# A change to a kernel

A Trainium2 kernel in raw Bass. Each change is traced through the code before it is run; then its result is given, and at the end why.

## The inputs

From the reference program:

~~~python
kernel_name = 'mk_adaln_ffn_d2_seqx_r8_b8cb38'
~~~

The reference program's inputs, by name, type and shape:

~~~text
x: float32 [8, 128, 512]
itok_B_3_7: int32 [8]
itok_B_2_6: int32 [8]
L0_cond_weight: float32 [8, 512, 512]
L0_ffn_gate_q: int32 [1792, 512]
L0_ffn_gate_absmax: float32 [14336]
L0_ffn_up_q: int32 [1792, 512]
L0_ffn_up_absmax: float32 [14336]
L0_ffn_down_q: int32 [512, 1792]
L0_ffn_down_absmax: float32 [14336]
L1_cond_W_gate: float32 [1376, 512]
L1_cond_W_up: float32 [1376, 512]
L1_cond_W_down: float32 [512, 1376]
L1_cond_A_gate: float32 [1, 16, 16, 512]
L1_cond_B_gate: float32 [1, 16, 1376, 16]
L1_cond_A_up: float32 [1, 16, 16, 512]
L1_cond_B_up: float32 [1, 16, 1376, 16]
L1_cond_A_down: float32 [1, 16, 16, 1376]
L1_cond_B_down: float32 [1, 16, 512, 16]
L1_ffn_w_gate: float32 [256, 512]
L1_ffn_s_wgate: float32 [256]
L1_ffn_w_up: float32 [256, 512]
L1_ffn_s_wup: float32 [256]
L1_ffn_w_down: float32 [512, 256]
L1_ffn_s_wdown: float32 [512]
L1_ffn_inv_gate: float32 [512]
L1_ffn_inv_up: float32 [512]
L1_ffn_inv_inter: float32 [256]
~~~

## The kernel

This version passes the check below. Parts that the changes do not touch are left out, as marked.

~~~python
from contextlib import ExitStack
import concourse.bass as bass
from concourse import mybir
ALU = mybir.AluOpType
ACT = mybir.ActivationFunctionType
AX_X = mybir.AxisListType.X
F32 = mybir.dt.float32
F32R = mybir.dt.float32r
BF16 = mybir.dt.bfloat16
I32 = mybir.dt.int32
I8 = mybir.dt.int8
P = 128
B, S, H = 8, 128, 512
T = B * S
HK = H // P
HALF = T // 2
# ... lines 17 to 21 left out
I1 = 256
IK = I1 // P
RANK = 16
R2 = 2 * RANK
LSTACK = 3 * R2
GU = HK * 2 * P
DM = MT // 2
DN = DM * P
NG = MT
ND = 2 * HK
HI, LO = 0, 1
QMAX = 127.0
# ... lines 34 to 41 left out
def build(nc, x_t, ids0, ids1, cond_w, nf_gu_q, nf_gu_s, nf_dn_q, nf_dn_s, w1_gu, w1_gu_last, w1_dn,
          lora_a, lora_b, lora_ad, lora_bd, wq_gu, wq_dn, rows, ident, rank_mask, batch_mask, out):
    n_exp0, n_exp1 = cond_w.shape[0], lora_a.shape[0]
    lora_sel = nc.dram_tensor("lora_sel", (R2, FT, B, P), F32, kind="Internal").ap()
    x1_tok = nc.dram_tensor("x1_tok", (B, P, H), F32, kind="Internal").ap()
    with ExitStack() as ctx:
# ... lines 48 to 55 left out
        def sem(name):
            return ctx.enter_context(nc.semaphore(name))
# ... lines 58 to 64 left out
        x_f = at("x_f", r_wide, [P, 4, HK, S], F32)
        cond_f = at("cond_f", r_wide + 2048 * 4, [P, 4, HK, H], F32)
        h_split = at("h_split", r_wide, [P, MT, 2, T], F32R)
        y_split = at("y_split", r_mid, [P, 2, HK, T], F32R)
        x1_split = at("x1_split", r_mid, [P, 2, HK, T], F32R)
        w_split = at("w_split", r_ring, [P, 2, 2, GU], F32R)
        stage = at("stage", r_stage, [P, 2, 2 * GU], F32)
        chunk_q = at("chunk_q", r_stage, [P, RING, GU], I32)
        chunk_f = at("chunk_f", r_stage, [P, RING, GU], F32)
# ... lines 74 to 84 left out
        wd_early = at("wd_early", o_tail + 4096 * 4, [P, 2, 2, H], F32R)
        wd_late = at("wd_late", r_mid, [P, 8, 2, H], F32R)
        wd_last = at("wd_last", o_tail, [P, 2, H], F32R)
        a_raw = at("a_raw", r_mid + 7 * T * 4, [P, B, HK * R2], F32)
        t_sel = at("t_sel", r_lut, [P, 2, T], F32)
        x1_cp = at("x1_cp", r_lut + 2048 * 4, [P, 4, H], F32)
        ad_split = at("ad_split", r_lut + 9 * I1 * 4, [P, 2, FT, B * RANK], F32R)
        ad_raw = at("ad_raw", o_tail + 4096 * 4, [P, B, FT * RANK], F32)
        td_blocks = at("td_blocks", o_tail + 1024 * 4, [P, T], F32)
        wqd_split = at("wqd_split", o_tail + 2048 * 4, [P, 2, IK, H], F32R)
        wqg_split = at("wqg_split", r_ring, [P, 2, HK, 2 * I1], F32R)
        consts = at("consts", r_lut, [P, 9 * I1], F32)
        q_t = at("q_t", r_lut + 2560 * 4, [P, 2, HK, P], F32R)
        qi_t = at("qi_t", r_lut + 4608 * 4, [P, IK, P], F32R)
        x2b = at("x2b", r_xs, [P, H], BF16)
        xsm = at("xsm", r_xs + 256 * 4, [P, 2, H], F32)
        q_b = at("q_b", r_xs + 1280 * 4, [P, 2, H], BF16)
        bd_all = at("bd_all", r_idx, [P, H], F32)
        gu_f = at("gu_f", r_stage + 1024 * 4, [P, 2, I1], F32)
        it_f = at("it_f", r_stage + 1536 * 4, [P, I1], F32)
        it_b = at("it_b", r_stage + 1792 * 4, [P, I1], BF16)
        qi_b = at("qi_b", r_stage + 1920 * 4, [P, I1], BF16)
        x1_res = at("x1_res", r_stage + 2048 * 4, [P, 2, H], F32)
        res = at("res", r_stage + 3072 * 4, [P, 2, H], F32)
# ... lines 109 to 111 left out
        quant = at("quant", region(64), [P, 2, 3], F32)
        quant_i = at("quant_i", region(32), [P, 2, 3], F32)
        batch_of = at("batch_of", region(32), [P, B], F32)
        keep = at("keep", region(32), [P, 2, 2], F32)
        ids_sb = at("ids_sb", region(64), [1, 2 * B], I32)
        ps = ctx.enter_context(nc.psum_tensor("ps", [P, 8, 512], F32))
        ps_b = [ps[:, i, :].bitcast(BF16) for i in range(8)]
        inv_gu = consts[:, 0:2 * H]
        inv_it = consts[:, 1024:1024 + I1]
        s_gu = consts[:, 1280:1280 + 2 * I1]
        s_dn = consts[:, 1792:1792 + H]
        ids_in = sem("ids_in")
        ident_in = sem("ident_in")
        mask_in = sem("mask_in")
        x_in = [sem(f"x_in{i}") for i in range(2)]
        cond_in = [sem(f"cond_in{i}") for i in range(4)]
        nf_in = [sem(f"nf_in{i}") for i in range(RING)]
        ident_done = sem("ident_done")
        pe_y, yhi, ylo = sem("pe_y"), sem("yhi"), sem("ylo")
        r_ready, lines, luts = sem("r_ready"), sem("lines"), sem("luts")
        scaled, split = sem("scaled"), sem("split")
        x1_back_f = sem("x1_back_f")
        pe_gu, pe_dn = sem("pe_gu"), sem("pe_dn")
        silu, hmul, hhi, hsplit = sem("silu"), sem("hmul"), sem("hhi"), sem("hsplit")
        x1add, x1split = sem("x1add"), sem("x1split")
        sel_done = [sem(f"sel_done{i}") for i in range(B)]
        a_in = sem("a_in")
        a_wide_done = sem("a_wide_done")
        pe_t, t_scaled, t_hi, t_lo = sem("pe_t"), sem("t_scaled"), sem("t_hi"), sem("t_lo")
        pe_x1, x1_out = sem("pe_x1"), sem("x1_out")
        x1_stored = [sem(f"x1_stored{i}") for i in range(4)]
        w1_in = [sem(f"w1_in{i}") for i in range(2)]
        w1hi, w1lo, bhi, blo = sem("w1hi"), sem("w1lo"), sem("bhi"), sem("blo")
        pe_f = sem("pe_f")
        fsilu, fmul, fhi, flo = sem("fsilu"), sem("fmul"), sem("fhi"), sem("flo")
        wd_in = [sem(f"wd_in{i}") for i in range(3)]
        wdhi, wdlo = sem("wdhi"), sem("wdlo")
        wq_in = [sem(f"wq_in{i}") for i in range(2)]
        wqhi, wqlo = sem("wqhi"), sem("wqlo")
        rows_in = sem("rows_in")
# ... lines 152 to 158 stand in the diff
        isteps, fsteps, res_done = sem("isteps"), sem("fsteps"), sem("res_done")
        stored = [sem(f"stored{i}") for i in range(2)]
        def wd(f, hl):
            if f < 2:
                return wd_early[:, f, hl, :]
            return wd_late[:, f - 2, hl, :] if f < FT - 1 else wd_last[0:FLAST, hl, :]
        def frows(f):
# ... lines 166 to 172 stand in the diff
        def _(sp):
            def nf_load(q_src, s_src, u, w):
                sp.dma_start(chunk_q[:, u, 0:w], q_src).then_inc(nf_in[u], 16)
                for half in range(2):
                    sp.dma_start(chunk_f[64 * half:64 * half + 64, u, 512:512 + w],
                                 s_src[half:half + 1, :].to_broadcast([64, w])).then_inc(nf_in[u], 16)
            def one(i):
                return bass.ds(i, 1)
            def gu_load(j, c, u):
                w = GU // 2
                cols = slice(c * w, (c + 1) * w)
                if isinstance(j, int):
                    nf_load(nf_gu_q[j, :, cols], nf_gu_s[j, :, cols], u, w)
                else:
                    nf_load(nf_gu_q[one(j), :, cols].rearrange("a p n -> (a p) n"),
                            nf_gu_s[one(j), :, cols].rearrange("a p n -> (a p) n"), u, w)
# ... lines 189 to 197 stand in the diff
                if b == 0:
                    sp.wait_ge(ids_in, 32)
# ... lines 200 to 207 stand in the diff
            for c in range(2):
                sp.wait_ge(scaled, 2 * (c + 1))
                gu_load(2, c, c)
            for c in range(2):
                sp.wait_ge(scaled, 2 * (c + 3))
                gu_load(3, c, 2 + c)
            for b in range(B):
                e = sp.value_load(ids_sb[0:1, B + b:B + b + 1], min_val=0, max_val=n_exp1 - 1)
                sp.dma_start(lora_sel[:, :, b, :], lora_b[one(e)].rearrange("a r (t f) -> (a r) t f", f=P)).then_inc(sel_done[b], 16)
                sp.dma_start(bd_all[RANK * b:RANK * (b + 1), :],
                             lora_bd[one(e)].rearrange("a p n -> (a p) n")).then_inc(bd_in, 16)
            with sp.Fori(2, NG // 2) as i:
                for u in range(RING):
                    sp.wait_ge(scaled, 2 * (RING * i + u - RING + 1))
                    gu_load(2 * i + u // 2, u % 2, u)
            for d in range(ND):
                for c in range(2):
                    g = 2 * (NG + d) + c
                    sp.wait_ge(scaled, 2 * (g - RING + 1))
                    cols = chunk(DN, c)
                    nf_load(nf_dn_q[d, :, cols], nf_dn_s[d, :, cols], g % RING, DN // 2)
# ... lines 229 to 235 left out
                if d == 4:
                    sp.wait_ge(pe_gu, 2 * NG)
# ... lines 238 to 240 left out
            def w1_load(j, slot, w_src, width):
                sp.dma_start(stage[:, slot, 0:HK * 2 * width], w_src).then_inc(w1_in[slot], 16)
                for g in range(3):
                    if width == P:
                        src = lora_sel[:, one(j)] if not isinstance(j, int) else lora_sel[:, j:j + 1]
                        sp.dma_start(stage[R2 * g:R2 * g + R2, slot, GU:2 * GU],
                                     src.rearrange("r a b f -> r (a b f)")).then_inc(w1_in[slot], 16)
                    else:
                        sp.dma_start(stage[R2 * g:R2 * g + R2, slot, GU:GU + B * width].rearrange("r (b f) -> r b f", b=B),
                                     lora_sel[:, FT - 1, :, 0:width]).then_inc(w1_in[slot], 16)
# ... lines 251 to 263 left out
            with sp.Fori(1, (FT - 1) // 2) as i:
# ... lines 265 to 283 left out
            sp.dma_start(consts[:, :], rows.to_broadcast([P, 9 * I1])).then_inc(rows_in, 16)
            sp.wait_ge(wdlo, 4)
            sp.dma_start(stage[:, 1, 0:2 * H].rearrange("p (t n) -> p t n", t=2),
                         w1_dn[8 * P:10 * P, :].rearrange("(t p) n -> p t n", p=P)).then_inc(wd_in[2], 16)
            sp.dma_start(stage[0:FLAST, 1, 2 * H:3 * H], w1_dn[10 * P:, :]).then_inc(wd_in[2], 16)
# ... lines 289 to 291 left out
            sp.dma_start(stage[:, 1, 0:IK * H], wq_dn).then_inc(wq_in[1], 16)
# ... lines 293 to 306 left out
        def _(pool):
            def nf_split(j, slot, n, c):
# ... lines 309 to 312 left out
                scale = chunk_f[:, u, 512:512 + w]
                cols = chunk(n, c)
                pool.wait_ge(luts, LUTS * (g + 1))
                pool.tensor_tensor(whole, code, scale, ALU.mult).then_inc(scaled, 1)
                if c == 0 and (not isinstance(j, int) or j >= 2):
                    if isinstance(j, int) and j >= NG + 2:
                        pool.wait_ge(pe_dn, j - NG - 1)
                    else:
                        pool.wait_ge(pe_gu, 2 * (j - 1))
                pool.tensor_tensor(w_split[:, slot, HI, cols], code, scale, ALU.mult).then_inc(scaled, 1)
                pool.wait_ge(scaled, 2 * (g + 1))
                pool.tensor_tensor(w_split[:, slot, LO, cols], whole, w_split[:, slot, HI, cols].bitcast(F32),
                                   ALU.subtract).then_inc(split, 1)
            def h_lo(j, slot, t):
                n = 2 * j + t
                cols = slice(t * HALF, (t + 1) * HALF)
                hj = h_split[:, j, :, :] if isinstance(j, int) else h_split[:, bass.ds(j, 1), :, :].rearrange("p a h n -> p (a h) n")
                pool.wait_ge(hhi, n + 1)
                pool.tensor_tensor(hj[:, LO, cols], xs[:, slot, cols], hj[:, HI, cols].bitcast(F32),
                                   ALU.subtract).then_inc(hsplit, 1)
            def x1_split_tile(o):
                for t in range(2):
                    cols = slice(t * HALF, (t + 1) * HALF)
                    n = 2 * o + t
                    x1 = xs[:, o % 2, cols] if o < HK - 1 else x1_f[:, o, cols]
                    hi, lo = x1_split[:, HI, o, cols], x1_split[:, LO, o, cols]
                    pool.wait_ge(x1add, n + 1)
                    pool.tensor_scalar(hi, x1, 1.0, 0.0, ALU.mult, ALU.add).then_inc(x1split, 1)
# ... lines 341 to 344 left out
            for j in range(2):
                nf_split(j, j, GU, 0)
                nf_split(j, j, GU, 1)
            with pool.Fori(1, NG // 2) as i:
                for par in range(2):
                    j = 2 * i + par
                    nf_split(j, par, GU, 0)
                    h_lo(j - 2, par, 0)
                    nf_split(j, par, GU, 1)
# ... lines 354 to 367 left out
        def _(act):
            def nf_lines(j, slot, n, c):
                g = 2 * j + c
                first = isinstance(j, int) and g < 1
                w = n // 2
                r = chunk_f[:, 2 * slot + c, 0:w]
                act.wait_ge(r_ready, g + 1)
                def line(dst, coef, free):
                    if free is not None and not first:
                        act.wait_ge(luts, LUTS * (g - 1) + free)
                    act.activation(dst, r, ACT.Copy, scale=coef[0], bias=coef[1]).then_inc(lines, 1)
                if not isinstance(j, int) or g >= 2:
                    act.wait_ge(split, g - 1)
                line(lut_p[:, c, 0:w], P_LINES[0], None)
                line(line_p[:, 0, 0:w], P_LINES[1], 1)
                line(lut_n[:, c, 0:w], N_LINES[0], None)
                line(line_p[:, 1, 0:w], P_LINES[2], 3)
                line(line_n[:, 0, 0:w], N_LINES[1], 4)
                line(line_p[:, 2, 0:w], P_LINES[3], 5)
                line(line_n[:, 1, 0:w], N_LINES[2], 6)
            def h_silu(j, par):
                for t in range(2):
                    n = 2 * j + t
                    act.wait_ge(pe_gu, n + 1)
                    if t == 0 and (not isinstance(j, int) or j >= 2):
                        act.wait_ge(hsplit, 2 * (j - 1))
                    act.activation(xs[:, par, t * HALF:(t + 1) * HALF], ps[:, 4 * par + 2 * t, :],
                                   ACT.Silu).then_inc(silu, 1)
            def copy(dst, src):
                return act.activation(dst, src, ACT.Copy)
            def h_hi(j, par):
                hj = h_split[:, j, :, :] if isinstance(j, int) else \
                    h_split[:, bass.ds(j, 1), :, :].rearrange("p a h n -> p (a h) n")
                for t in range(2):
# ... lines 402 to 414 stand in the diff
                nf_lines(j, j % 2, GU, 0)
                h_silu(j - 2, j % 2)
                nf_lines(j, j % 2, GU, 1)
                h_hi(j - 2, j % 2)
            with act.Fori(2, NG // 2) as i:
                for par in range(2):
                    j = 2 * i + par
                    nf_lines(j, par, GU, 0)
                    h_silu(j - 2, par)
                    nf_lines(j, par, GU, 1)
                    h_hi(j - 2, par)
            for j in range(NG, NG + 2):
                nf_lines(j, j % 2, DN, 0)
                h_silu(j - 2, j % 2)
                nf_lines(j, j % 2, DN, 1)
                h_hi(j - 2, j % 2)
            with act.Fori((NG + 2) // 2, (NG + ND) // 2) as i:
                for par in range(2):
                    nf_lines(2 * i + par, par, DN, 0)
                    nf_lines(2 * i + par, par, DN, 1)
# ... lines 435 to 437 left out
            copy(a_wide[:], a_rep).then_inc(a_wide_done, 1)
            def w1_hi(j, par, width):
# ... lines 440 to 442 left out
                n = HK * 2 * width
                copy(w_split[:, par, HI, 0:n], stage[:, par, 0:n]).then_inc(w1hi, 1)
                if isinstance(j, int) and j < 2:
                    act.wait_ge(pe_dn, ND)
                copy(b_stack[0:LSTACK, par, :, 0:width],
                     stage[0:LSTACK, par, GU:GU + B * width].rearrange("r (b f) -> r b f", b=B)).then_inc(bhi, 1)
            def w1_fill(j, par):
                return 64 * (j // 2 + 1) if isinstance(j, int) else 32 * (j - par) + 64
            def f_silu(j, par, rows_):
                for t in range(2):
# ... lines 453 to 456 left out
                    act.activation(xs[0:rows_, par, t * HALF:(t + 1) * HALF], ps[0:rows_, 4 * par + 2 * t, :],
                                   ACT.Silu).then_inc(fsilu, 1)
            def f_hi(j, par, rows_):
                aj = act_split[0:rows_, j, :, :] if isinstance(j, int) else \
                    act_split[0:rows_, bass.ds(j, 1), :, :].rearrange("p a h n -> p (a h) n")
                for t in range(2):
                    act.wait_ge(fmul, 2 * j + t + 1)
                    cols = slice(t * HALF, (t + 1) * HALF)
                    copy(aj[:, HI, cols], xs[0:rows_, par, cols]).then_inc(fhi, 1)
# ... lines 466 to 469 left out
            for g in range(2):
                for t in range(2):
                    act.activation(t_sel[0:LSTACK, g, t * HALF:(t + 1) * HALF], ps[0:LSTACK, 6 + t, :], ACT.Copy,
                                   scale=mask[0:LSTACK, g:g + 1]).then_inc(t_scaled, 1)
            act.wait_ge(t_scaled, 4)
            copy(t_stack[0:LSTACK].rearrange("r g n -> r (g n)"), t_sel[0:LSTACK].rearrange("r g n -> r (g n)")).then_inc(t_hi, 1)
# ... lines 476 to 483 left out
            copy(ad_split[:, HI].rearrange("p f (b r) -> p b f r", b=B),
                 ad_raw[:].rearrange("p b (f r) -> p b f r", r=RANK)).then_inc(adhi, 1)
            with act.Fori(2, (FT - 1) // 2) as i:
# ... lines 487 to 492 left out
            def wd_hi(f):
# ... lines 494 to 496 left out
                copy(wd(f, HI), stage[0:r, (fill + 1) % 2, (f % 4) * H:(f % 4 + 1) * H]).then_inc(wdhi, 1)
# ... lines 498 to 511 left out
            copy(wqg_split[:, HI].rearrange("p k n -> p (k n)"), stage[:, 0, :]).then_inc(wqhi, 1)
            act.wait_ge(wq_in[1], 16)
            copy(wqd_split[:, HI].rearrange("p k n -> p (k n)"), stage[:, 1, 0:IK * H]).then_inc(wqhi, 1)
            for b in range(1, B + 3):
                if b <= B:
                    act.wait_ge(pe_main, b)
                    if b >= 2:
                        act.wait_ge(qsteps, QS * (b - 1))
                    copy(x2b[:], ps[:, (b - 1) % 2, :]).then_inc(x2b_done, 1)
                if 3 <= b:
                    act.wait_ge(pe_ti, b - 2)
                    if b >= 4:
# ... lines 524 to 535 stand in the diff
        @block.vector
        def _(dve):
            def nf_r(slot, c, w, fill):
                u = 2 * slot + c
                dve.wait_ge(nf_in[u], 48 * fill)
                dve.tensor_scalar(chunk_f[:, u, 0:w], chunk_q[:, u, 0:w], -7.0, None, ALU.add).then_inc(r_ready, 1)
            def nf_lut(j, slot, n, c, n2, fill=None, between=None):
                g = 2 * j + c
                w = n // 2
                p_, n_ = lut_p[:, c, 0:w], lut_n[:, c, 0:w]
                r = chunk_f[:, 2 * slot + c, 0:w]
                dve.wait_ge(lines, LINES * g + 2)
                dve.scalar_tensor_tensor(out=p_, in0=p_, scalar=0.0, in1=line_p[:, 0, 0:w], op0=ALU.max,
                                         op1=ALU.max).then_inc(luts, 1)
                dve.wait_ge(lines, LINES * g + 3)
                dve.scalar_tensor_tensor(out=n_, in0=r, scalar=N_LINES[3][0], in1=n_, op0=ALU.mult,
                                         op1=ALU.min).then_inc(luts, 1)
                if between is not None:
                    h_mul(between, slot, 1)
                for k in range(1, 3):
                    dve.wait_ge(lines, LINES * g + 2 + 2 * k)
                    dve.wait_ge(luts, LUTS * g + 2 * k - 1)
                    dve.tensor_tensor(p_, p_, line_p[:, k, 0:w], ALU.max).then_inc(luts, 1)
                    dve.wait_ge(lines, LINES * g + 3 + 2 * k)
                    dve.wait_ge(luts, LUTS * g + 2 * k)
                    dve.tensor_tensor(n_, n_, line_n[:, k - 1, 0:w], ALU.min).then_inc(luts, 1)
                if n2:
                    nf_r(1 - slot, c, n2 // 2, (j + 1) // 2 + 1 if fill is None else fill)
                dve.wait_ge(luts, LUTS * g + 6)
                dve.scalar_tensor_tensor(out=p_, in0=n_, scalar=0.0, in1=p_, op0=ALU.min, op1=ALU.add).then_inc(luts, 1)
            def h_mul(j, par, t):
                cols = slice(t * HALF, (t + 1) * HALF)
                dve.wait_ge(silu, 2 * j + t + 1)
                dve.tensor_tensor(xs[:, par, cols], xs[:, par, cols], ps[:, 4 * par + 2 * t + 1, :],
                                  ALU.mult).then_inc(hmul, 1)
            def sub(dst, whole, hi):
# ... lines 572 to 585 stand in the diff
                    nf_lut(j, par, GU, 0, GU, i + 1 + par)
                    h_mul(j - 2, par, 0)
                    nf_lut(j, par, GU, 1, GU, i + 1 + par, between=j - 2)
            for j in range(NG - 2, NG + 2):
                n, n2 = GU if j < NG else DN, GU if j + 1 < NG else DN
                nf_lut(j, j % 2, n, 0, n2)
                h_mul(j - 2, j % 2, 0)
                nf_lut(j, j % 2, n, 1, n2, between=j - 2)
            def x1_add(o, par):
                for t in range(2):
                    cols = slice(t * HALF, (t + 1) * HALF)
                    dve.wait_ge(pe_dn, 2 * (o + 1))
                    dve.wait_ge(x_in[par], 16 * (o // 2 + 1))
                    x1 = xs[:, par, cols] if o < HK - 1 else x1_f[:, o, cols]
                    dve.tensor_tensor(x1, xs[:, par, cols], ps[:, 2 * o + t, :], ALU.add).then_inc(x1add, 1)
            for o in range(1, HK):
                more = DN if o < HK - 1 else 0
                nf_lut(NG + 2 * o, 0, DN, 0, DN)
                nf_lut(NG + 2 * o, 0, DN, 1, DN)
                nf_lut(NG + 2 * o + 1, 1, DN, 0, more)
                x1_add(o - 1, (o - 1) % 2)
                nf_lut(NG + 2 * o + 1, 1, DN, 1, more)
            dve.wait_ge(pe_dn, ND - 1)
            for o in range(HK - 1):
                dve.wait_ge(x1split, 4 * (o + 1))
                dve.tensor_tensor(x1_f[:, o, :], x1_split[:, HI, o, :].bitcast(F32), x1_split[:, LO, o, :].bitcast(F32),
                                  ALU.add).then_inc(x1_back_f, 1)
            x1_add(HK - 1, (HK - 1) % 2)
            def w1_lo(j, par, width):
                n = HK * 2 * width
                dve.wait_ge(w1hi, j + 1)
                sub(w_split[:, par, LO, 0:n], stage[:, par, 0:n], w_split[:, par, HI, 0:n]).then_inc(w1lo, 1)
                mid = slice(R2, 2 * R2)
                dve.wait_ge(bhi, j + 1)
                sub(b_stack[mid, par, :, 0:width],
                    stage[mid, par, GU:GU + B * width].rearrange("r (b f) -> r b f", b=B),
                    b_stack[mid, par, :, 0:width]).then_inc(blo, 1)
            def f_mul(j, par, rows_):
                for t in range(2):
                    cols = slice(t * HALF, (t + 1) * HALF)
                    dve.wait_ge(fsilu, 2 * j + t + 1)
                    dve.tensor_tensor(xs[0:rows_, par, cols], xs[0:rows_, par, cols],
                                      ps[0:rows_, 4 * par + 2 * t + 1, :], ALU.mult).then_inc(fmul, 1)
            def f_lo(j, par, rows_):
                aj = act_split[0:rows_, j, :, :] if isinstance(j, int) else \
                    act_split[0:rows_, bass.ds(j, 1), :, :].rearrange("p a h n -> p (a h) n")
                for t in range(2):
                    cols = slice(t * HALF, (t + 1) * HALF)
                    dve.wait_ge(fhi, 2 * j + t + 1)
                    sub(aj[:, LO, cols], xs[0:rows_, par, cols], aj[:, HI, cols]).then_inc(flo, 1)
            w1_lo(0, 0, P)
            w1_lo(1, 1, P)
            for b in range(B):
# ... lines 639 to 641 left out
                dve.tensor_copy(x1_cp[:, b % 4, :], ps[:, 4 + b % 2, :]).then_inc(x1_out, 1)
            dve.wait_ge(t_hi, 1)
            top_ = slice(2 * R2, 3 * R2)
            sub(t_stack[top_].rearrange("r g n -> r (g n)"), t_sel[top_].rearrange("r g n -> r (g n)"),
# ... lines 646 to 651 left out
            sub(ad_split[:, LO].rearrange("p f (b r) -> p b f r", b=B), ad_raw[:].rearrange("p b (f r) -> p b f r", r=RANK),
                ad_split[:, HI].rearrange("p f (b r) -> p b f r", b=B)).then_inc(adlo, 1)
            with dve.Fori(2, (FT - 1) // 2) as i:
# ... lines 655 to 660 left out
            def wd_lo(f):
# ... lines 662 to 664 left out
                sub(wd(f, LO), stage[0:r, (fill + 1) % 2, (f % 4) * H:(f % 4 + 1) * H], wd(f, HI)).then_inc(wdlo, 1)
# ... lines 666 to 677 left out
            dve.wait_ge(pe_td, 1)
            for t in range(2):
                own = batch_of[:, 4 * t:4 * t + 4].rearrange("p (b a) -> p b a", a=1).to_broadcast([P, 4, S])
                dve.tensor_tensor(td_blocks[:, t * HALF:(t + 1) * HALF].rearrange("p (b s) -> p b s", b=4),
                                  ps[:, 4 + t, :].rearrange("p (b s) -> p b s", b=4), own, ALU.mult).then_inc(td_cp, 1)
            dve.wait_ge(wqhi, 1)
            sub(wqg_split[:, LO].rearrange("p k n -> p (k n)"), stage[:, 0, :],
                wqg_split[:, HI].rearrange("p k n -> p (k n)")).then_inc(wqlo, 1)
            dve.wait_ge(wqhi, 2)
# ... lines 687 to 725 stand in the diff
                    if g == 0:
                        dve.wait_ge(gsteps, n0 + 1)
                        dve.engine_nop().then_inc(g_scaled, 1)
                dve.wait_ge(gsteps, n0 + 2)
                dve.wait_ge(g_silu, b + 1)
                dve.tensor_tensor(gu_f[:, 0, :], gu_f[:, 0, :], gu_f[:, 1, :], ALU.mult).then_inc(gsteps, 1)
                dve.wait_ge(gsteps, n0 + 3)
                dve.tensor_scalar(it_b[:], gu_f[:, 0, :], 10.0, -10.0, ALU.min, ALU.max).then_inc(gsteps, 1)
                dve.wait_ge(gsteps, n0 + 4)
                dve.tensor_tensor(it_f[:], it_b[:], inv_it, ALU.mult).then_inc(gsteps, 1)
                dve.wait_ge(gsteps, n0 + 5)
                if b >= 2:
                    dve.wait_ge(res_done, b - 1)
                dve.tensor_reduce(quant_i[:, b % 2, 0:1], it_f[:], AX_X, ALU.max, apply_absolute_value=True).then_inc(gsteps, 1)
                dve.wait_ge(gsteps, n0 + 6)
                dve.tensor_scalar(quant_i[:, b % 2, 1:2], quant_i[:, b % 2, 0:1], 1.0 / QMAX, 1e-8, ALU.mult, ALU.max).then_inc(gsteps, 1)
                dve.wait_ge(gsteps, n0 + 7)
                dve.reciprocal(quant_i[:, b % 2, 2:3], quant_i[:, b % 2, 1:2]).then_inc(gsteps, 1)
                dve.wait_ge(gsteps, n0 + 8)
                dve.tensor_scalar(it_f[:], it_f[:], quant_i[:, b % 2, 2:3], QMAX, ALU.mult, ALU.min).then_inc(gsteps, 1)
                dve.wait_ge(gsteps, n0 + 9)
                dve.tensor_scalar(it_f[:], it_f[:], -QMAX, ROUND, ALU.max, ALU.add).then_inc(isteps, 1)
# ... lines 748 to 751 left out
            def final(b):
# ... lines 753 to 756 left out
                dve.scalar_tensor_tensor(out=res[:, b % 2, :], in0=ps[:, 6, :], scalar=quant_i[:, b % 2, 1:2], in1=s_dn,
                                         op0=ALU.mult, op1=ALU.mult).then_inc(fsteps, 1)
                dve.wait_ge(fsteps, b + 1)
                dve.tensor_tensor(res[:, b % 2, :], res[:, b % 2, :], x1_res[:, b % 2, :], ALU.add).then_inc(res_done, 1)
            dve.wait_ge(rows_in, 16)
            for b in range(1, B + 3):
                if 0 < b <= B:
                    quantise(b - 1)
                if 2 <= b < B + 2:
                    inter(b - 2)
                if 3 <= b:
                    final(b - 3)
# ... lines 769 to 778 stand in the diff
                                c = (2 * k + g) * width
                                mm = pe.matmul(ps[0:width, bank0 + 2 * t + g, :], w[:, hw, c:c + width],
                                               src[:, hx, k, t * HALF:(t + 1) * HALF],
                                               start=(k == 0 and n == 0),
                                               stop=(lora is None and k == HK - 1 and n == 2))
                        if lora is not None:
                            if t == 0 and g == 0:
                                lora_ready()
                            for i in range(B // 2):
                                b = t * B // 2 + i
                                mm = pe.matmul(ps[0:width, bank0 + 2 * t + g, i * S:(i + 1) * S],
                                               b_stack[0:LSTACK, lora, b, 0:width],
# ... lines 791 to 813 stand in the diff
                    nf_unit(2 * i + par, par, True)
            with pe.Fori(0, HK) as o:
                for mh in range(2):
                    d = 2 * o + mh
                    pe.wait_ge(split, 2 * (NG + 1) + 2 * d)
                    if mh == 0:
                        pe.wait_ge(hmul, 2 * NG - 2)
                        pe.wait_ge(hsplit, 2 * (NG - 1))
                    else:
                        pe.wait_ge(hmul, 2 * NG)
                        pe.wait_ge(hsplit, 2 * NG)
                    for t in range(2):
                        bank = bass.ds(2 * o + t, 1)
                        for m in range(DM):
                            for n, (hw, hx) in enumerate(PASSES):
                                mm = pe.matmul(ps[:, bank, :].rearrange("p a n -> p (a n)"),
                                               w_split[:, mh, hw, m * P:(m + 1) * P],
# ... lines 831 to 833 left out
                    mm.then_inc(pe_dn, 1)
# ... lines 835 to 837 left out
            for b in range(B):
                for k in range(HK):
                    mm = pe.matmul(ps[0:LSTACK, 6 + b // 4, (b % 4) * S:(b % 4 + 1) * S],
                                   a_wide[:, b * HK + k, :, :].rearrange("p c r -> p (c r)"),
                                   x1_f[:, k, b * S:(b + 1) * S], start=(k == 0), stop=(k == HK - 1))
            mm.then_inc(pe_t, 1)
            pe.wait_ge(ident_in, 16)
            for b in range(B):
                if b >= 2:
                    pe.wait_ge(x1_out, b - 1)
                for o in range(HK):
                    mm = pe.transpose(ps[:, 4 + b % 2, o * P:(o + 1) * P], x1_f[:, o, b * S:(b + 1) * S], ident_f[:])
                mm.then_inc(pe_x1, 1)
# ... lines 851 to 854 left out
            def ffn_unit(j, par, width, freed):
# ... lines 856 to 859 left out
                if freed:
                    pe.wait_ge(fmul, 2 * (j - 1))
                gate_up(w_split[:, par], x1_split, 4 * par, width, pe_f, lora=par)
# ... lines 863 to 866 left out
            with pe.Fori(1, (FT - 1) // 2) as i:
# ... lines 868 to 870 left out
            def main(b, fs):
                for f in fs:
# ... lines 873 to 876 left out
                    for n, (ha, hw) in enumerate(PASSES):
                        pe.matmul(ps[:, b % 2, :], act_split[0:r, f, ha, b * S:(b + 1) * S], wd(f, hw),
# ... lines 879 to 881 left out
            for f in range(FT):
# ... lines 883 to 885 left out
                for t in range(2):
                    for n, (hw, ha) in enumerate(PASSES):
                        mm = pe.matmul(ps[:, 4 + t, :], ad_split[0:r, hw, f, :],
                                       act_split[0:r, f, ha, t * HALF:(t + 1) * HALF],
                                       start=(f == 0 and n == 0), stop=(f == FT - 1 and n == 2))
            mm.then_inc(pe_td, 1)
            for b in range(B + 3):
# ... lines 893 to 896 left out
                        pe.wait_ge(fmul, 2 * FT)
                    main(b, range(0, 4))
                if 3 <= b:
                    pe.wait_ge(qi_done, b - 2)
                    if b >= 4:
                        pe.wait_ge(qit_cp, b - 3)
                    for k in range(IK):
                        mm = pe.transpose(ps_b[5][:, k * P:(k + 1) * P], qi_b[:, k * P:(k + 1) * P], ident_b[:])
                    mm.then_inc(pe_ti, 1)
# ... lines 906 to 920 stand in the diff
                        pe.wait_ge(td_cp, 2)
                        pe.wait_ge(bd_in, 16 * B)
                    pe.matmul(ps[:, b % 2, :], td_blocks[:, b * S:(b + 1) * S], bd_all[:], start=False,
                              stop=True).then_inc(pe_main, 1)
                if 3 <= b:
                    pe.wait_ge(qit_cp, b - 2)
                    if b >= 4:
                        pe.wait_ge(res_done, b - 3)
                    pe.wait_ge(wqlo, 2)
                    for k in range(IK):
                        for hl in range(2):
                            mm = pe.matmul(ps[:, 6, :], qi_t[:, k, :], wqd_split[:, hl, k, :],
# ... lines 933 to 949 stand in the diff
    from concourse.bass_utils import run_bass_kernel_spmd
    v = {k: np.asarray(a) for k, a in inputs.items()}
    def gate_up_units(gate, up, width):
        parts = [w.reshape(-1, width, HK, P).transpose(0, 3, 2, 1) for w in (gate, up)]
        return np.stack(parts, axis=3).reshape(-1, P, HK * 2 * width)
    def lora_pair(gate, up):
        return np.concatenate([gate, up], axis=-1)
    full = (FT - 1) * P
    scale_parts = [v[n].reshape(MT, P, HK, 2).transpose(0, 3, 2, 1) for n in ("L0_ffn_gate_absmax", "L0_ffn_up_absmax")]
# ... lines 959 to 971 left out
    arrays = {
        "x_t": v["x"].reshape(T, H).T.reshape(HK, P, T),
        "ids0": v["itok_B_3_7"].reshape(1, B),
        "ids1": v["itok_B_2_6"].reshape(1, B),
        "cond_w": v["L0_cond_weight"].transpose(0, 2, 1).reshape(-1, HK, P, H).transpose(0, 2, 1, 3).reshape(-1, P, HK * H),
        "nf_gu_q": gate_up_units(v["L0_ffn_gate_q"], v["L0_ffn_up_q"], P),
        "nf_gu_s": np.stack(scale_parts, axis=3).reshape(MT, 2, GU),
# ... lines 979 to 987 left out
        "wq_gu": np.concatenate([v[n].T.reshape(HK, P, I1).transpose(1, 0, 2) for n in ("L1_ffn_w_gate", "L1_ffn_w_up")],
                                axis=2).reshape(P, HK * 2 * I1),
        "wq_dn": v["L1_ffn_w_down"].T.reshape(IK, P, H).transpose(1, 0, 2).reshape(P, IK * H),
# ... lines 991 to 1002 left out
    aps.append(nc.dram_tensor("out_0", (B, S, H), F32, kind="ExternalOutput").ap())
# ... lines 1004 to 1006 left out
~~~

## The check

Each version is built for the chip and then run in the instruction-level simulator with its race detector on. The run must end, and the outputs must be finite and agree with the reference within bounds. A version can fail by a data race, a semaphore race, a deadlock, NaN or inf, wrong values, a read of memory that it has not written, or a refusal by the build. The simulator fills memory that was never written with NaN and refuses most reads of bytes that still belong to an earlier tile. The race detector takes semaphore waits and drains, with what follows from them, as order. Queue order serves between TensorE's matmuls and transposes, except in the row-tile case below; on another engine it does not order a compute instruction's write after an earlier compute instruction's read, whatever the distance. It also counts as data races, when nothing orders them, two engines on one PSUM bank and 32-partition quadrant, reads included; two matmuls from different row tiles of one tiling mode into one bank and quadrant; and two Pool instructions in which different Q7 cores both read or both write the same 16 partitions, the cores being counted from each operand's start partition. A wait on an engine's compute instruction covers its earlier compute instructions. Most reads of SBUF or PSUM bytes last written under another tensor's name are refused, padding included.

## Change 1, to the kernel above

~~~diff
--- before.py
+++ after.py
@@ -152,7 +152,7 @@
         ad_in, bd_in = sem("ad_in"), sem("bd_in")
         adhi, adlo = sem("adhi"), sem("adlo")
         pe_td, td_cp, pe_main, x2b_done = sem("pe_td"), sem("td_cp"), sem("pe_main"), sem("x2b_done")
-        xm_done, qsteps, pe_tq, qt_cp = sem("xm_done"), sem("qsteps"), sem("pe_tq"), sem("qt_cp")
+        qsteps, pe_tq, qt_cp = sem("qsteps"), sem("pe_tq"), sem("qt_cp")
         pe_g, gsteps, g_scaled, g_silu = sem("pe_g"), sem("gsteps"), sem("g_scaled"), sem("g_silu")
         qi_done, pe_ti, qit_cp, pe_out = sem("qi_done"), sem("pe_ti"), sem("qit_cp"), sem("pe_out")
         x1_back = [sem(f"x1_back{i}") for i in range(2)]
@@ -166,7 +166,7 @@
             return P if f < FT - 1 else FLAST
         def chunk(n, c):
             return slice(c * n // 2, (c + 1) * n // 2)
-        QS = 11
+        QS = 14
         GS = 9
         block = ctx.enter_context(nc.Block())
         @block.sync
@@ -189,9 +189,6 @@
             sp.dma_start(ids_sb[:, 0:B], ids0).then_inc(ids_in, 16)
             sp.dma_start(ids_sb[:, B:], ids1).then_inc(ids_in, 16)
             for b in range(B):
-                if b == 4:
-                    for g in range(2, 4):
-                        gu_load(1, g - 2, g)
                 if b >= 4:
                     sp.wait_ge(pe_y, b - 3)
                 sp.dma_start(x_f[:, b % 4], x_t[:, :, b * S:(b + 1) * S].rearrange("k p s -> p k s")).then_inc(cond_in[b % 4], 16)
@@ -200,8 +197,9 @@
                 e = sp.value_load(ids_sb[0:1, b:b + 1], min_val=0, max_val=n_exp0 - 1)
                 sp.dma_start(cond_f[:, b % 4].rearrange("p k n -> p (k n)"),
                              cond_w[one(e)].rearrange("a p n -> (a p) n")).then_inc(cond_in[b % 4], 16)
-                if b in (1, 2):
-                    gu_load(0, b - 1, b - 1)
+                if b in (0, 1, 4, 5):
+                    g = b if b < 2 else b - 2
+                    gu_load(g // 2, g % 2, g)
             sp.dma_start(ident_f[:], ident).then_inc(ident_in, 16)
             sp.dma_start(mask[0:LSTACK, :], rank_mask).then_inc(mask_in, 16)
             sp.dma_start(batch_of[:], batch_mask).then_inc(mask_in, 16)
@@ -402,13 +400,20 @@
                     cols = slice(t * HALF, (t + 1) * HALF)
                     act.wait_ge(hmul, 2 * j + t + 1)
                     copy(hj[:, HI, cols], xs[:, par, cols]).then_inc(hhi, 1)
-            for i in range(2):
-                nf_lines(i, i, GU, 0)
-                nf_lines(i, i, GU, 1)
-                for b in range(4 * i, 4 * i + 4):
-                    act.wait_ge(pe_y, b + 1)
-                    copy(y_split[:, HI, :, b * S:(b + 1) * S],
-                         ps[:, b, :].rearrange("p (o s) -> p o s", o=HK)).then_inc(yhi, 1)
+            def y_hi(b):
+                act.wait_ge(pe_y, b + 1)
+                copy(y_split[:, HI, :, b * S:(b + 1) * S],
+                     ps[:, b, :].rearrange("p (o s) -> p o s", o=HK)).then_inc(yhi, 1)
+            nf_lines(0, 0, GU, 0)
+            nf_lines(0, 0, GU, 1)
+            for b in range(4):
+                y_hi(b)
+            nf_lines(1, 1, GU, 0)
+            y_hi(4)
+            y_hi(5)
+            nf_lines(1, 1, GU, 1)
+            y_hi(6)
+            y_hi(7)
             act.wait_ge(ident_in, 16)
             copy(ident_b[:], ident_f[:]).then_inc(ident_done, 1)
             for j in range(2, 4):
@@ -524,12 +529,14 @@
                         act.wait_ge(pe_out, b - 3)
                     copy(qi_t[:].rearrange("p k s -> p (k s)"), ps_b[5][:, 0:IK * P]).then_inc(qit_cp, 1)
                 if b <= B:
-                    act.wait_ge(pe_tq, b)
-                    if b >= 2:
-                        act.wait_ge(pe_g, b - 1)
-                    else:
-                        act.wait_ge(pe_td, 1)
-                    copy(q_t[:].rearrange("p g k s -> p (g k s)"), ps_b[3][:, 0:2 * HK * P]).then_inc(qt_cp, 1)
+                    for g in range(2):
+                        act.wait_ge(pe_tq, 2 * b - 1 + g)
+                        if b >= 2:
+                            act.wait_ge(pe_g, 2 * b - 3 + g)
+                        else:
+                            act.wait_ge(pe_td, 1)
+                        copy(q_t[:, g].rearrange("p k s -> p (k s)"),
+                             ps_b[2 + g][:, 0:HK * P]).then_inc(qt_cp, 1)
                 if 2 <= b <= B + 1:
                     act.wait_ge(g_scaled, b - 1)
                     act.activation(gu_f[:, 0, :], gu_f[:, 0, :], ACT.Silu).then_inc(g_silu, 1)
@@ -572,14 +579,25 @@
                 return dve.tensor_tensor(dst, whole, hi.bitcast(F32), ALU.subtract)
             nf_r(0, 0, GU // 2, 1)
             nf_r(0, 1, GU // 2, 1)
-            for i in range(2):
-                nf_lut(i, i, GU, 0, GU)
-                nf_lut(i, i, GU, 1, GU)
-                for b in range(4 * i, 4 * i + 4):
-                    dve.wait_ge(yhi, b + 1)
-                    tok = slice(b * S, (b + 1) * S)
-                    sub(y_split[:, LO, :, tok], ps[:, b, :].rearrange("p (o s) -> p o s", o=HK),
-                        y_split[:, HI, :, tok]).then_inc(ylo, 1)
+            def y_lo(b):
+                dve.wait_ge(yhi, b + 1)
+                tok = slice(b * S, (b + 1) * S)
+                sub(y_split[:, LO, :, tok], ps[:, b, :].rearrange("p (o s) -> p o s", o=HK),
+                    y_split[:, HI, :, tok]).then_inc(ylo, 1)
+            nf_lut(0, 0, GU, 0, 0)
+            nf_lut(0, 0, GU, 1, 0)
+            for b in range(4):
+                y_lo(b)
+            nf_r(1, 0, GU // 2, 1)
+            nf_lut(1, 1, GU, 0, 0)
+            y_lo(4)
+            y_lo(5)
+            nf_r(1, 1, GU // 2, 1)
+            nf_lut(1, 1, GU, 1, 0)
+            y_lo(6)
+            y_lo(7)
+            nf_r(0, 0, GU // 2, 2)
+            nf_r(0, 1, GU // 2, 2)
             with dve.Fori(1, NG // 2 - 1) as i:
                 for par in range(2):
                     j = 2 * i + par
@@ -687,39 +705,34 @@
             sub(wqd_split[:, LO].rearrange("p k n -> p (k n)"), stage[:, 1, 0:IK * H],
                 wqd_split[:, HI].rearrange("p k n -> p (k n)")).then_inc(wqlo, 1)
             def quantise(b):
-                n0 = QS * b
                 dve.wait_ge(x2b_done, b + 1)
                 for g in range(2):
-                    dve.tensor_tensor(xsm[:, g, :], x2b[:], inv_gu[:, g * H:(g + 1) * H], ALU.mult).then_inc(xm_done, 1)
-                for g in range(2):
-                    dve.wait_ge(xm_done, 2 * b + g + 1)
+                    n0 = QS * b + 7 * g
+                    dve.tensor_tensor(xsm[:, g, :], x2b[:], inv_gu[:, g * H:(g + 1) * H], ALU.mult).then_inc(qsteps, 1)
+                    dve.wait_ge(qsteps, n0 + 1)
                     dve.tensor_reduce(quant[:, g, 0:1], xsm[:, g, :], AX_X, ALU.max,
                                       apply_absolute_value=True).then_inc(qsteps, 1)
-                dve.wait_ge(qsteps, n0 + 2)
-                dve.tensor_scalar(quant[:, :, 1], quant[:, :, 0], 1.0 / QMAX, 1e-8, ALU.mult, ALU.max).then_inc(qsteps, 1)
-                dve.wait_ge(qsteps, n0 + 3)
-                dve.reciprocal(quant[:, :, 2], quant[:, :, 1]).then_inc(qsteps, 1)
-                dve.wait_ge(qsteps, n0 + 4)
-                for g in range(2):
-                    dve.tensor_scalar(xsm[:, g, :], xsm[:, g, :], quant[:, g, 2:3], QMAX, ALU.mult, ALU.min).then_inc(qsteps, 1)
-                for g in range(2):
-                    dve.wait_ge(qsteps, n0 + 5 + g)
+                    if b >= 2:
+                        dve.wait_ge(gsteps, GS * (b - 2) + 2)
+                    dve.wait_ge(qsteps, n0 + 2)
+                    scale = keep[:, b % 2, g:g + 1]
+                    dve.tensor_scalar(scale, quant[:, g, 0:1], 1.0 / QMAX, 1e-8, ALU.mult, ALU.max).then_inc(qsteps, 1)
+                    dve.wait_ge(qsteps, n0 + 3)
+                    dve.reciprocal(quant[:, g, 1:2], scale).then_inc(qsteps, 1)
+                    dve.wait_ge(qsteps, n0 + 4)
+                    dve.tensor_scalar(xsm[:, g, :], xsm[:, g, :], quant[:, g, 1:2], QMAX, ALU.mult, ALU.min).then_inc(qsteps, 1)
+                    dve.wait_ge(qsteps, n0 + 5)
                     dve.tensor_scalar(xsm[:, g, :], xsm[:, g, :], -QMAX, ROUND, ALU.max, ALU.add).then_inc(qsteps, 1)
-                if b >= 1:
-                    dve.wait_ge(pe_tq, b)
-                for g in range(2):
-                    dve.wait_ge(qsteps, n0 + 7 + g)
+                    if b >= 1:
+                        dve.wait_ge(pe_tq, 2 * b - 1 + g)
+                    dve.wait_ge(qsteps, n0 + 6)
                     dve.tensor_scalar(q_b[:, g, :], xsm[:, g, :], -ROUND, None, ALU.add).then_inc(qsteps, 1)
-                dve.wait_ge(qsteps, n0 + 10)
-                if b >= 2:
-                    dve.wait_ge(gsteps, GS * (b - 2) + 2)
-                dve.tensor_copy(keep[:, b % 2, :], quant[:, :, 1]).then_inc(qsteps, 1)
             def inter(b):
                 n0 = GS * b
-                dve.wait_ge(pe_g, b + 1)
                 dve.wait_ge(qsteps, QS * (b + 1))
                 for g in range(2):
-                    step = dve.scalar_tensor_tensor(out=gu_f[:, g, :], in0=ps[:, 4, g * I1:(g + 1) * I1],
+                    dve.wait_ge(pe_g, 2 * b + g + 1)
+                    step = dve.scalar_tensor_tensor(out=gu_f[:, g, :], in0=ps[:, 4 + 3 * g, 0:I1],
                                                    scalar=keep[:, b % 2, g:g + 1], in1=s_gu[:, g * I1:(g + 1) * I1],
                                                    op0=ALU.mult, op1=ALU.mult)
                     step.then_inc(gsteps, 1)
@@ -769,10 +782,8 @@
         @block.tensor
         def _(pe):
             PASSES = [(HI, HI), (HI, LO), (LO, HI)]
-            def gate_up(w, src, bank0, width, done, lora=None, second=None):
-                for t in range(2):
-                    if t == 1 and second is not None:
-                        pe.wait_ge(second, B)
+            def gate_up(w, src, bank0, width, done, lora=None, halves=(0, 1)):
+                for t in halves:
                     for g in range(2):
                         for k in range(HK):
                             for n, (hw, hx) in enumerate(PASSES):
@@ -791,23 +802,25 @@
                                                t_stack[0:LSTACK, g, b * S:(b + 1) * S],
                                                start=False, stop=(i == B // 2 - 1))
                     mm.then_inc(done, 1)
-            with pe.Fori(0, B // 4) as i:
+            def y_batches(i):
                 for u in range(4):
                     pe.wait_ge(cond_in[u], 32 * i + 32)
-                    bank = bass.ds(4 * i + u, 1)
                     for o in range(HK):
                         for k in range(HK):
-                            mm = pe.matmul(ps[:, bank, o * S:(o + 1) * S].rearrange("p a n -> p (a n)"),
-                                           cond_f[:, u, k, o * P:(o + 1) * P], x_f[:, u, k, :],
-                                           start=(k == 0), stop=(k == HK - 1))
+                            mm = pe.matmul(ps[:, 4 * i + u, o * S:(o + 1) * S], cond_f[:, u, k, o * P:(o + 1) * P],
+                                           x_f[:, u, k, :], start=(k == 0), stop=(k == HK - 1))
                     mm.then_inc(pe_y, 1)
-            def nf_unit(j, par, freed):
+            def nf_unit(j, par, freed, halves=(0, 1)):
                 pe.wait_ge(split, 2 * (j + 1))
                 if freed:
                     pe.wait_ge(hmul, 2 * (j - 1))
-                gate_up(w_split[:, par], y_split, 4 * par, P, pe_gu, second=ylo if not freed and par == 0 else None)
+                gate_up(w_split[:, par], y_split, 4 * par, P, pe_gu, halves=halves)
+            y_batches(0)
             pe.wait_ge(ylo, B // 2)
-            nf_unit(0, 0, False)
+            nf_unit(0, 0, False, (0,))
+            y_batches(1)
+            pe.wait_ge(ylo, B)
+            nf_unit(0, 0, False, (1,))
             nf_unit(1, 1, False)
             with pe.Fori(1, NG // 2) as i:
                 for par in range(2):
@@ -906,15 +919,15 @@
                 if b < B:
                     main(b, range(4, 9))
                 if 0 < b <= B:
-                    pe.wait_ge(qsteps, QS * b)
                     pe.wait_ge(ident_done, 1)
-                    if b >= 2:
-                        pe.wait_ge(qt_cp, b - 1)
                     for g in range(2):
+                        pe.wait_ge(qsteps, QS * b - 7 * (1 - g))
+                        if b >= 2:
+                            pe.wait_ge(qt_cp, 2 * b - 3 + g)
                         for k in range(HK):
-                            mm = pe.transpose(ps_b[3][:, (g * HK + k) * P:(g * HK + k + 1) * P],
+                            mm = pe.transpose(ps_b[2 + g][:, k * P:(k + 1) * P],
                                               q_b[:, g, k * P:(k + 1) * P], ident_b[:])
-                    mm.then_inc(pe_tq, 1)
+                        mm.then_inc(pe_tq, 1)
                 if b < B:
                     main(b, range(9, FT))
                     if b == 0:
@@ -933,17 +946,17 @@
                                            start=(k == 0 and hl == 0), stop=(k == IK - 1 and hl == 1))
                     mm.then_inc(pe_out, 1)
                 if 0 < b <= B:
-                    pe.wait_ge(qt_cp, b)
                     pe.wait_ge(wqlo, 2)
                     if b >= 2:
                         pe.wait_ge(gsteps, GS * (b - 2) + 2)
                     for g in range(2):
+                        pe.wait_ge(qt_cp, 2 * b - 1 + g)
                         cols = slice(g * I1, (g + 1) * I1)
                         for k in range(HK):
                             for hl in range(2):
-                                mm = pe.matmul(ps[:, 4, cols], q_t[:, g, k, :], wqg_split[:, hl, k, cols],
+                                mm = pe.matmul(ps[:, 4 + 3 * g, 0:I1], q_t[:, g, k, :], wqg_split[:, hl, k, cols],
                                                start=(k == 0 and hl == 0), stop=(k == HK - 1 and hl == 1))
-                    mm.then_inc(pe_g, 1)
+                        mm.then_inc(pe_g, 1)
 def kernel(**inputs):
     import numpy as np
     import concourse.bacc as bacc
~~~

### Trace

**1. The diff, hunk by hunk.**
- Semaphores: `xm_done` goes; `QS` rises from 11 to 14.
- SP: weight loads g=0..3 (slot u=g, `nf_in[g]`) move to after the loads of b=0, 1, 4, 5.
- ACT start: `y_hi(b)` is split out, and batches 4..7 interleave with `nf_lines(1, ...)`.
- ACT late: two `q_t` copies per batch, from banks 2 and 3; `pe_tq`, `pe_g` and `qt_cp` count two per batch.
- DVE start: `y_lo(b)` interleaved, `nf_r` taken out of the first four `nf_lut` calls.
- DVE late: `quantise` runs per g, seven `qsteps` each, and writes `keep` directly; `inter` reads banks 4 and 7.
- PE start: `halves` replaces `second`; `y_batches(0)`, half 0 of unit 0, `y_batches(1)`, half 1.
- PE late: transposes into `ps_b[2 + g]`, gate/up matmuls into `ps[:, 4 + 3 * g, 0:I1]`.

**2. Can the start deadlock?** SP issues b=0, g=0, b=1, g=1, b=2, b=3 with no wait on compute except `ids_in`. It then waits `pe_y` 1, 2, 3, 4 for b=4..7. PE's `y_batches(0)` needs only `cond_in[u]` >= 32 (two DMAs of 16), so `pe_y` reaches 4.
PE then waits `ylo` 4. DVE reaches `y_lo(0..3)` after two `nf_lut` calls, which need g=0 and 1, both already issued. ACT does `nf_lines(0)` twice and then `y_hi(0..3)`.
Half 0 of unit 0 waits `split` 2, which Pool supplies for g=0, 1. `y_batches(1)` waits `cond_in` 64, issued after `pe_y` <= 4. No cycle to this point.

**3. Continuation.** DVE `nf_r(1, 0, GU // 2, 1)` needs `nf_in[2]` 48, issued after b=5's predecessor b=4 (`pe_y` 1). ACT `nf_lines(1, 1, GU, 0)` waits `r_ready` 3, exactly this increment, and `split` 1. Then `y_hi(4)`, `y_hi(5)` feed `y_lo(4)`, `y_lo(5)`. `nf_r(1, 1, ...)` gives `r_ready` 4 for g=3. `y_hi(7)` and `y_lo(7)` give `ylo` 8, which PE awaits for half 1. The order of steps on ACT and DVE matches, so neither waits on something behind the other.

**4. `r_ready` and fills.** Increments: (0,0) 1, (0,1) 2, (1,0) 3, (1,1) 4, then (0,0) and (0,1) with fill 2 give 5 and 6. The loop at i=1 begins with j=2, g=4, which needs 5, and its own `nf_r(1, 0)` uses fill i+1+par = 2. The sequence is intact. With `n2` 0 an `nf_lut` still makes seven `luts` increments.

**5. Does the moved `nf_r(0, c, GU // 2, 2)` overwrite `chunk_f` still being read?** It waits `nf_in[c]` 96, whose DMA follows `scaled` 2 or 4, hence `luts` for g=0 or 1. The binding of Pool's `whole` is left out; if it lies there, its last read increments `split`. DVE has by then waited for the `lines` of g=3, before which ACT did `act.wait_ge(split, g - 1)` = 2. That covers both.

**6. Banks at the start.** Half 0 writes banks 0 and 1 after `ylo` 4, which follows `yhi` 4, so ACT and DVE have left banks 0..3. `y_batches(1)` writes banks 4..7; `y_hi(b)` reads bank b only after `pe_y` b+1, and `y_lo(b)` only after `yhi` b+1. Half 1 (banks 2, 3) and unit 1 (banks 4..7) follow `ylo` 8. `y_split` tokens 0..511 are complete at `ylo` 4. Each unit still adds 2 to `pe_gu`: for unit 0, one per call.

**7. Does `h_split`, over `x_f` and `cond_f`, start too early now that batches are read later?** `h_hi(0)` stands on ACT after `y_hi(7)`, which waited `pe_y` 8. Pool's LO writes wait `hhi`. All input reads are over.

**8. `quantise` counts.** Per g: multiply 1, reduce 2, scale 3, reciprocal 4, scaling 5, rounding 6, `q_b` 7. So g=0 of batch b-1 ends at 14b-7 and g=1 at 14b, equal to PE's `QS * b - 7 * (1 - g)`. For b=1 these are 7 and 14; for b=4, 49 and 56; for b=8, 105 and 112.

**9. Same-engine hazards with `xm_done` gone.** VectorE queue order does not make a read after a write safe, as the Trainium skill's VectorE page says of its DRAIN. Each dependent step waits: n0+1 before the reduce, n0+2 before `scale`, n0+3 before the reciprocal, n0+4 before scaling (also covering the reduce's read of `xsm`), n0+5 and n0+6 after that.
Next batch: could the first multiply overwrite `xsm[:, g]` while the old `q_b` step reads it? DVE waits `x2b_done` b+1, and ACT made that copy after `qsteps` QS*b, so all of the earlier `quantise` is complete. The same chain protects `quant` and `x2b`.

**10. `keep`.** `scale` is written only after `gsteps` GS*(b-2)+2, both reads by `inter(b-2)`. `inter(b)` waits `qsteps` QS*(b+1) before reading. Old column 2 of `quant` has no printed reader left.

**11. Doubled semaphores.** In round b, g: `pe_tq` is 2(b-1)+g+1 = 2b-1+g, ACT's wait. Reuse of `q_t[:, g]` waits `pe_g` 2b-3+g, the previous round's same g. PE reuses bank 2+g at `qt_cp` 2b-3+g, the previous copy of that g. `quantise(b)` rewrites `q_b[:, g]` after `pe_tq` 2b-1+g, round b's transpose. The gate matmul waits `qt_cp` 2b-1+g. `inter(b)` waits `pe_g` 2b+g+1. At b=8: `pe_tq` 15, 16; `qt_cp` 15, 16; `pe_g` for the last `inter(7)` 15, 16. All agree.

**12. Late banks.** Main uses 0 and 1, transposes 2 and 3, gate 4, `qi` 5, output 6, up 7. Earlier holders: `f_silu` reads bank 2, `f_mul` reads bank 7, and PE printed `pe.wait_ge(fmul, 2 * FT)` ahead of main's first range; each `f_mul` waited `fsilu`. Bank 4 is held by the `td_cp` reader, closed by `pe.wait_ge(td_cp, 2)`.
Each round, banks 4 and 7 are rewritten after `gsteps` GS*(b-2)+2, both DVE reads. The omitted lines cannot be checked for another use of bank 2 or 7.

**13. Operands.** A transpose output is 512 bf16, 1 KiB, in one bank; a gate output is 256 fp32. Each bank carries one open group, so `start` clears nothing live; per the Trainium skill's PSUM page `first_mm` clears a whole bank's bits, and separate banks keep g=0 clear of g=1. `inter` has one PSUM tensor input.

**14. Late deadlock.** PE round b gate waits `inter(b-2)`, which waits `pe_g` 2b-2 from round b-1. ACT's `q_t` copies need `pe_tq` of round b and `pe_g` of round b-1, and its silu follows. `quantise(b-1)` needs `pe_main` b, from round b-1. Every dependence goes to an earlier position.

**15. Weighing.** No fault is found. The riskiest new access is the first bank 2 transpose and bank 7 matmul, closed by `pe.wait_ge(fmul, 2 * FT)` and then by `qt_cp` and `gsteps`. The version is forecast to pass, with the omitted lines as the remaining risk.

Verdict before the run: it passes the check (chance of passing: 88 in 100).

### Result

The version passed the check.

## Why change 1 passed

A near version failed with a data race:

~~~text
PsumBankConflict: PSUM bank conflict (core 0): PE WRITE(ps) and the earlier Activation READ(ps) both use PSUM bank 3, partitions 0-31, and nothing orders them: the earlier instruction is Activation instruction #461 and engine PE is only synchronized with Activation instructions through #460.
Prior Instruction I-1955 : ACT Activation wait:S[pe_td]>=1 out=[dt.float32r@q_t_80_set:[[1024, 128], [1, 512]]] in=[dt.bfloat16@ps_set+3072:[[8192, 128], [1, 512]], 0, 1, 0] func=ActivationFunctionType.Copy  update:S[qt_cp]++1
[cut]
~~~

From that version to this one:

~~~diff
--- before.py
+++ after.py
@@ -537,5 +537,5 @@
                             act.wait_ge(pe_td, 1)
                         copy(q_t[:, g].rearrange("p k s -> p (k s)"),
-                             ps_b[3][:, g * HK * P:(g + 1) * HK * P]).then_inc(qt_cp, 1)
+                             ps_b[2 + g][:, 0:HK * P]).then_inc(qt_cp, 1)
                 if 2 <= b <= B + 1:
                     act.wait_ge(g_scaled, b - 1)
@@ -733,5 +733,5 @@
                 for g in range(2):
                     dve.wait_ge(pe_g, 2 * b + g + 1)
-                    step = dve.scalar_tensor_tensor(out=gu_f[:, g, :], in0=ps[:, 4, g * I1:(g + 1) * I1],
+                    step = dve.scalar_tensor_tensor(out=gu_f[:, g, :], in0=ps[:, 4 + 3 * g, 0:I1],
                                                    scalar=keep[:, b % 2, g:g + 1], in1=s_gu[:, g * I1:(g + 1) * I1],
                                                    op0=ALU.mult, op1=ALU.mult)
@@ -926,5 +926,5 @@
                             pe.wait_ge(qt_cp, 2 * b - 3 + g)
                         for k in range(HK):
-                            mm = pe.transpose(ps_b[3][:, (g * HK + k) * P:(g * HK + k + 1) * P],
+                            mm = pe.transpose(ps_b[2 + g][:, k * P:(k + 1) * P],
                                               q_b[:, g, k * P:(k + 1) * P], ident_b[:])
                         mm.then_inc(pe_tq, 1)
@@ -955,5 +955,5 @@
                         for k in range(HK):
                             for hl in range(2):
-                                mm = pe.matmul(ps[:, 4, cols], q_t[:, g, k, :], wqg_split[:, hl, k, cols],
+                                mm = pe.matmul(ps[:, 4 + 3 * g, 0:I1], q_t[:, g, k, :], wqg_split[:, hl, k, cols],
                                                start=(k == 0 and hl == 0), stop=(k == HK - 1 and hl == 1))
                         mm.then_inc(pe_g, 1)
~~~

The split handshakes could most easily have broken inside one round. PE increments `pe_tq` after the g=0 transposes, ACT's `act.wait_ge(pe_tq, 2 * b - 1 + g)` releases the g=0 copy, and PE goes on to g=1. For b=1 the g=1 transposes wait only on `ident_done` and `qsteps`, and neither follows that copy.

What keeps it right is `ps_b[2 + g]`: ACT reads bank 2 while PE writes bank 3.

The near version kept both halves in `ps_b[3]`. Its message shows ACT I-1955, which waits `pe_td` and reads at 3072 = 3 × 1024 bf16 elements, so the b=1, g=0 copy in bank 3. The PE instruction is cut off; likely it is a g=1 transpose. Disjoint columns do not help: the deciding rule, in the message and on the PSUM page, is per bank and quadrant.

`ps[:, 4 + 3 * g, 0:I1]` separates PE's g=1 matmuls from DVE's g=0 read in the same way; that pair likely conflicted too, but no message shows it.

Before change 1 one bank was safe: `pe_tq` and `pe_g` rose only after both halves, and each bank's next writes waited on `qt_cp` or `gsteps`.

The PSUM page makes this collision real on trn2; chip behaviour of either version was not run.

The trace in hindsight. Steps 11 and 12 decided the forecast: the doubled counts agree, and transposes and gate/up outputs have four separate banks, 2, 3, 4 and 7. The central risk was only half closed. No step tested ACT's g=0 copy against PE's g=1 transposes of the same round, or DVE's g=0 read against PE's g=1 matmuls. Step 13 credits separate banks with protecting accumulation bits, and step 15 names first use of banks 2 and 7 as riskiest, where the near version failed within a round. Steps 5 and 12 left doubts over lines left out, `whole` and other uses of banks 2 and 7; the pass settles these for the simulator only.

To carry over. When one completion signal for a PSUM bank is split into per-half signals, check whether the consumer of the first half can read while TensorE writes the second; disjoint columns in the same bank and quadrant do not make that safe.
